# A change to a kernel

A Trainium2 kernel in Tile. Each change is traced through the code before it is run; then its result is given, and at the end why.

## The inputs

The reference program's inputs, by name, type and shape:

~~~text
x: float32 [6250, 64]
src: int32 [206250]
dst: int32 [206250]
edge_attr_64: float32 [206250, 64]
L0_gnn_W3: float32 [128, 64]
L0_gnn_b3: float32 [128]
L0_gnn_W4: float32 [64, 128]
L0_gnn_b4: float32 [64]
L2_gnn_mlp_w1: float32 [64, 64]
L2_gnn_mlp_b1: float32 [64]
L2_gnn_mlp_w2: float32 [64, 64]
L2_gnn_mlp_b2: float32 [64]
L2_gnn_Bw: float32 [64, 64]
L2_gnn_Bb: float32 [64]
L2_gnn_Cw: float32 [64, 64]
L2_gnn_Cb: float32 [64]
L2_gnn_pAw: float32 [64, 64]
L2_gnn_pAb: float32 [64]
L2_gnn_pBw: float32 [64, 64]
L2_gnn_pBb: float32 [64]
~~~

## The kernel

This version passes the check below. Parts that the changes do not touch are left out, as marked.

~~~python
from contextlib import ExitStack
import concourse.bass as bass
import concourse.tile as tile
from concourse import mybir
from concourse.masks import make_identity, make_lower_triangular
from concourse._compat import with_exitstack
F32 = mybir.dt.float32
BF16 = mybir.dt.bfloat16
FP16 = mybir.dt.float16
I32 = mybir.dt.int32
AF = mybir.ActivationFunctionType
OP = mybir.AluOpType
AX = mybir.AxisListType
P = 128
N = 6250
D = 64
NB = 49
NP = NB * P
CB = 7
NC = NB // CB
W = CB * P
E = 206250
J = 8
G = -(-E // (P * J))
EP = G * P * J
# ... lines 26 to 54 left out
):
    nc = tc.nc
    PSUM = bass.MemoryType.PSUM
    const = ctx.enter_context(tc.tile_pool(name="const", bufs=1))
    dram = ctx.enter_context(tc.tile_pool(name="dram", bufs=1, space=bass.MemoryType.DRAM))
    NA = NP * NP // L
    A = dram.tile([NA + P, L], F32, name="A")
    A_chunks = A[:NA, :].rearrange("(c p f) l -> c p (f l)", c=NC, p=P)
    lines = dram.tile([EP], I32, name="lines")
    sums = [dram.tile([NP + P, D], F32, name=f"sums{k}") for k in range(NT)]
    Vp_dram = dram.tile([NP, D], F32, name="Vp_dram")
    ident = const.tile([P, P], F32, name="ident")
# ... lines 67 to 76 left out
    eps = const.tile([P, 1], F32, name="eps")
# ... lines 78 to 80 left out
    X = const.tile([P, NB, D], F32, name="X")
    nc.scalar.dma_start(X, x.rearrange("(b p) f -> p b f", p=P))
    src_i = const.tile([P, G, J], I32, name="src_i")
    nc.sync.dma_start(src_i, src.rearrange("(g p j) -> p g j", p=P, j=J))
    dst_i = const.tile([P, G, J], I32, name="dst_i")
    nc.sync.dma_start(dst_i, dst.rearrange("(g p j) -> p g j", p=P, j=J))
    def column(v, copies, name):
        n = v.shape[0]
        t = const.tile([n * copies, 1], F32, name=name)
        for k in range(copies):
            nc.scalar.dma_start(t[k * n:(k + 1) * n, :], v.unsqueeze(1))
        return t
    def rows(v, name):
        t = const.tile([P, v.shape[0]], F32, name=name)
        nc.scalar.dma_start(t, v.partition_broadcast(P))
        return t
# ... lines 97 to 102 left out
    W3_sb = const.tile([P, D], F32, name="W3_sb")
    nc.scalar.dma_start(W3_sb, W3)
    W4_sb = const.tile([D, P], F32, name="W4_sb")
    nc.scalar.dma_start(W4_sb, W4)
    b3_c = column(b3, 1, "b3_c")
    b4_r = rows(b4, "b4_r")
# ... lines 109 to 127 left out
    W3T = const.tile([D, P], F32, name="W3T")
    W4T = const.tile([P, D], F32, name="W4T")
    deg_dst = const.tile([P, NB], F32, name="deg_dst")
# ... lines 131 to 139 left out
        ipool = ph.enter_context(tc.tile_pool(name="ipool", bufs=1))
# ... lines 141 to 174 left out
        nc.vector.scalar_tensor_tensor(line, s_lo, float(NB), s_hi, op0=OP.mult, op1=OP.add)
        nc.vector.scalar_tensor_tensor(line, chunk, float(NP - 1), line, op0=OP.mult, op1=OP.add)
        nc.vector.scalar_tensor_tensor(line, line, float(CB), d_hi, op0=OP.mult, op1=OP.add)
# ... lines 178 to 182 left out
        digits = {}
# ... lines 184 to 199 left out
            first = bw.tile([P, J, P], BF16, name="first")
            nc.vector.tensor_mul(first, eq, over_tiles)
            before = bw.tile([P, J], I32, name="before")
# ... lines 203 to 218 left out
                lo = bw.tile([P, J, P], BF16, name="lo")
                is_digit(lo, side + "_lo", g)
                hi = bw.tile([P, J, NB], BF16, name="hi")
# ... lines 222 to 227 left out
    node = ctx.enter_context(tc.tile_pool(name="node", bufs=1))
    stat = ctx.enter_context(tc.tile_pool(name="stat", bufs=2))
    def over_features(v, n=NB):
        return v.unsqueeze(2).to_broadcast([P, n, D])
    def over_blocks(v, n):
        return v.unsqueeze(1).to_broadcast([P, n, D])
    def inverse_root(deg, loops, name):
        t = node.tile([P, NB], F32, name=name)
        nc.vector.tensor_scalar(t, deg, float(loops), 1.0, op0=OP.add, op1=OP.max)
        nc.scalar.activation(t, t, AF.Sqrt)
        nc.vector.reciprocal(t, t)
        if not loops:
            some = stat.tile([P, NB], F32, name="some")
            nc.vector.tensor_scalar_min(some, deg, 1.0)
            nc.vector.tensor_mul(t, t, some)
        return t
    norm0 = inverse_root(deg_dst, 1, "norm0")
    norm1 = inverse_root(deg_src, 0, "norm1")
    norm3 = inverse_root(deg_dst, 0, "norm3")
    def normed(scale=None):
        m = stat.tile([P, NB], F32, name="m")
        nc.vector.tensor_reduce(m, X, axis=AX.X, op=OP.add)
        nc.vector.tensor_scalar_mul(m, m, 1.0 / D)
        H = node.tile([P, NB, D], F32, name="H")
        nc.vector.tensor_sub(H, X, over_features(m))
        q = node.tile([P, NB, D], F32, name="q")
        nc.vector.tensor_mul(q, H, H)
        v = stat.tile([P, NB], F32, name="v")
        nc.vector.tensor_reduce(v, q, axis=AX.X, op=OP.add)
        nc.scalar.activation(v, v, AF.Sqrt, bias=eps, scale=1.0 / D)
        nc.vector.reciprocal(v, v)
        nc.vector.scalar_tensor_tensor(H, H, 0.0, over_features(v), op0=OP.max, op1=OP.mult)
        if scale is None:
            return H, None
        U = node.tile([P, NB, D], F32, name="U", bufs=2)
        nc.vector.tensor_mul(U, H, over_features(scale))
        return H, U
    def blocks(c):
        return slice(c * CB, (c + 1) * CB)
    def to_features(pool, psum, t, c):
        p = psum.tile([D, W], F32, name="p_feat")
        for k in range(CB):
            nc.tensor.transpose(p[:, k * P:(k + 1) * P], t[:, c * CB + k, :], ident)
        o = pool.tile([D, W], F32, name="feat")
        nc.scalar.activation(o[:, :512], p[:, :512], AF.Copy)
        nc.vector.tensor_copy(o[:, 512:], p[:, 512:])
        return o
    def to_nodes(psum, t):
        p = psum.tile([P, CB, D], F32, name="p_node")
        for k in range(CB):
            nc.tensor.transpose(p[:, k, :], t[:, k * P:(k + 1) * P], ident[:D, :D])
        return p
# ... lines 280 to 287 left out
            p = psum.tile([D, 2, 512], F32, name="p_sum")
# ... lines 289 to 302 left out
            p = psum.tile([D, W], F32, name="p_sum")
# ... lines 304 to 306 left out
                    p_t = psum.tile([P, W], F32, name="p_t", bufs=2)
# ... lines 308 to 321 left out
    with ExitStack() as ph:
        apool = ph.enter_context(tc.tile_pool(name="apool", bufs=3))
        wpool = ph.enter_context(tc.tile_pool(name="wpool", bufs=2))
        H, U = normed(norm0)
        U2 = node.tile([P, NB, D], F32, name="U", bufs=2)
        with tc.tile_pool(name="ps0", bufs=1, space=PSUM) as psum:
            def hidden(c, y):
                z = wpool.tile([P, CB, D], F32, name="z")
                nc.vector.tensor_add(z, y, U[:, blocks(c), :])
                nc.vector.tensor_mul(z, z, over_features(norm0[:, blocks(c)], CB))
                zT = to_features(wpool, psum, z, 0)
                h = wpool.tile([P, W], F32, name="h")
                p_h = psum.tile([P, W], F32, name="p_h")
                for lo, hi in PIECES:
                    nc.tensor.matmul(p_h[:, lo:hi], W3T, zT[:, lo:hi], start=True, stop=True)
                    nc.scalar.activation(h[:, lo:hi], p_h[:, lo:hi], AF.Relu, bias=b3_c)
                p_v = psum.tile([P, CB, D], F32, name="p_node")
                for k in range(CB):
                    nc.tensor.matmul(p_v[:, k, :], h[:, k * P:(k + 1) * P], W4T,
                                     start=True, stop=True)
                nc.vector.tensor_mul(U2[:, blocks(c), :], p_v,
                                     over_features(norm0[:, blocks(c)], CB))
# ... lines 344 to 352 left out
        with tc.tile_pool(name="ps1", bufs=1, space=PSUM) as psum:
# ... lines 354 to 358 left out
        H, _ = normed()
        with tc.tile_pool(name="ps2", bufs=2, space=PSUM) as psum:
            for c in range(NC):
                hT = to_features(wpool, psum, H, c)
                aT = wpool.tile([D, W], F32, name="aT")
                for lo, hi in PIECES:
                    p_a = psum.tile([D, 512], F32, name="p_a")
# ... lines 366 to 368 left out
                p_v = psum.tile([P, CB, D], F32, name="p_v")
# ... lines 370 to 376 left out
    with ExitStack() as ph:
        mpool = ph.enter_context(tc.tile_pool(name="mpool", bufs=3))
        ps_a = ph.enter_context(tc.tile_pool(name="ps_a", bufs=1, space=PSUM))
        ps_b = ph.enter_context(tc.tile_pool(name="ps_b", bufs=2, space=PSUM))
        def fetch(g):
            v = mpool.tile([P, J, D], F32, name="v")
            for j in range(J):
                nc.gpsimd.indirect_dma_start(
                    out=v[:, j, :], out_offset=None, in_=Vp_dram[:, :],
                    in_offset=bass.IndirectOffsetOnAxis(ap=src_i[:, g, j:j + 1], axis=0))
            return v
        def messages(g, v):
# ... lines 389 to 426 left out
            first = mpool.tile([P, J, P], BF16, name="first")
            nc.vector.tensor_mul(first, eq, over_tiles)
            before = mpool.tile([P, J], I32, name="before")
# ... lines 430 to 438 left out
            for j in range(J):
                nc.gpsimd.indirect_dma_start(
                    out=sums[j % NT][:, :],
                    out_offset=bass.IndirectOffsetOnAxis(ap=idx[:, j:j + 1], axis=0),
# ... lines 443 to 448 left out
        total = node.tile([P, NB, D], F32, name="q")
# ... lines 450 to 464 left out
    with ExitStack() as ph:
        apool = ph.enter_context(tc.tile_pool(name="apool", bufs=3))
        wpool = ph.enter_context(tc.tile_pool(name="wpool", bufs=2))
        psum = ph.enter_context(tc.tile_pool(name="ps3", bufs=2, space=PSUM))
        H, U = normed(norm3)
        for layer in range(3):
            V = node.tile([P, NB, D], F32, name="U", bufs=2) if layer < 2 else None
            def propagated(c, y):
                z = wpool.tile([P, CB, D], F32, name="z")
                s3 = over_features(norm3[:, blocks(c)], CB)
                nc.vector.tensor_mul(z, y, s3)
                if V is not None:
                    nc.vector.tensor_mul(V[:, blocks(c), :], z, s3)
                h = H[:, blocks(c), :]
                nc.vector.tensor_add(h, h, z)
                if V is None:
                    o = X[:, blocks(c), :]
                    nc.vector.scalar_tensor_tensor(o, h, 0.25, o, op0=OP.mult, op1=OP.add)
                    lo, hi = c * W, min((c + 1) * W, N)
                    full = (hi - lo) // P
                    nc.sync.dma_start(
                        out[lo:lo + full * P, :].rearrange("(b p) f -> p b f", p=P),
                        o[:, :full, :])
                    if lo + full * P < hi:
                        nc.sync.dma_start(out[lo + full * P:hi, :], o[:hi - lo - full * P, full, :])
            gather(apool, wpool, psum, U, propagated)
            U = V
ET = mybir.EngineType
COUNT = mybir.dt.float8e4
K1 = EP // P
LOOK = 101
NS = K1 // LOOK * P
# ... lines 497 to 506 stand in the diff
def window(g):
    per = N / E
    lo = max(int(g * P * J * per) - DRIFT, 0) // QN
    hi = min(int((g + 1) * P * J * per) + DRIFT, NP - 1) // QN
    assert hi - lo < P // QN
    return lo
def halves(g):
    b, q = divmod(window(g), P // QN)
    return [(b, q, P // QN)] + [(b + 1, 0, q)] * (q > 0 and b + 1 < NB)
@with_exitstack
def fast(ctx, tc, bad, x, src, dst, edge_attr, W3, b3, W4, b4, w1, b1, w2, b2, Bw, Bb, Cw, Cb,
         pAw, pAb, pBw, pBb, out):
    nc = tc.nc
    PSUM = bass.MemoryType.PSUM
    const = ctx.enter_context(tc.tile_pool(name="const", bufs=1))
# ... lines 522 to 528 stand in the diff
    Vp_dram = dram.tile([NP, D], F32, name="Vp_dram")
    ident = const.tile([P, P], F32, name="ident")
    make_identity(nc, ident)
    ident_b = const.tile([P, P], BF16, name="ident_b")
    nc.vector.tensor_copy(ident_b, ident)
    twice = const.tile([P, D], F32, name="twice")
    nc.vector.tensor_add(twice, ident[:, :D], ident[:, D:])
    eps = const.tile([P, 1], F32, name="eps")
    nc.vector.memset(eps, EPS)
    def column(v, copies, name):
        n = v.shape[0]
        t = const.tile([n * copies, 1], F32, name=name)
        for k in range(copies):
            nc.scalar.dma_start(t[k * n:(k + 1) * n, :], v.unsqueeze(1))
        return t
    def rows(v, name):
        t = const.tile([P, v.shape[0]], F32, name=name)
        nc.scalar.dma_start(t, v.partition_broadcast(P))
        return t
    def diagonal(m, name, pool=const):
# ... lines 549 to 553 left out
    node = ctx.enter_context(tc.tile_pool(name="node", bufs=1, reuse_waits="tile"))
    stat = ctx.enter_context(tc.tile_pool(name="stat", bufs=2, reuse_waits="tile"))
    deg_dst = const.tile([P, NB], F32, name="deg_dst")
    missed = const.tile([P, 3], F32, name="missed")
    def blocks(c):
        return slice(c * CB, (c + 1) * CB)
    def over_features(v, n=CB):
        return v.unsqueeze(2).to_broadcast([P, n, D])
    def over_blocks(v, n):
        return v.unsqueeze(1).to_broadcast([P, n, D])
    def inverse_root(deg, loops, name):
        t = node.tile([P, NB], F32, name=name)
        nc.vector.tensor_scalar(t, deg, float(loops), 1.0, op0=OP.add, op1=OP.max)
        nc.scalar.activation(t, t, AF.Sqrt)
        nc.vector.reciprocal(t, t)
        if not loops:
            some = stat.tile([P, NB], F32, name="some")
            nc.vector.tensor_scalar_min(some, deg, 1.0)
            nc.vector.tensor_mul(t, t, some)
        return t
    def normed(h, X_c):
        m = stat.tile([P, CB], F32, name="m")
        nc.vector.tensor_reduce(m, X_c, axis=AX.X, op=OP.add)
        nc.vector.tensor_scalar_mul(m, m, 1.0 / D)
        nc.vector.tensor_sub(h, X_c, over_features(m))
        q = stat.tile([P, CB, D], F32, name="q")
        nc.vector.tensor_mul(q, h, h)
        v = stat.tile([P, CB], F32, name="v")
        nc.vector.tensor_reduce(v, q, axis=AX.X, op=OP.add)
        nc.scalar.activation(v, v, AF.Sqrt, bias=eps, scale=1.0 / D)
        nc.vector.reciprocal(v, v)
        nc.vector.scalar_tensor_tensor(h, h, 0.0, over_features(v), op0=OP.max, op1=OP.mult)
    def of_nodes(pool):
        return pool.tile([P, NB, 3, D], BF16, name="U3")
    def split(u, U3, c):
        u3 = U3[:, blocks(c), :, :]
        nc.scalar.activation(u3[:, :, 0, :], u, AF.Copy)
        r = stat.tile([P, CB, D], F32, name="r")
        nc.vector.tensor_sub(r, u, u3[:, :, 0, :])
        nc.scalar.activation(u3[:, :, 1, :], r, AF.Copy)
        nc.vector.tensor_sub(u3[:, :, 2, :], r, u3[:, :, 1, :])
    def add_whole(z, U3, c):
        u3 = U3[:, blocks(c), :, :]
        r = stat.tile([P, CB, D], F32, name="r")
        nc.vector.tensor_add(r, u3[:, :, 0, :], u3[:, :, 1, :])
        nc.vector.tensor_add(r, r, u3[:, :, 2, :])
        nc.vector.tensor_add(z, z, r)
    def to_features(pool, psum, t):
        o = pool.tile([D, W], F32, name="feat")
        for lo, hi in ((0, 4), (4, CB)):
            p = psum.tile([P, 512], F32, name="p_node")
            for k in range(lo, hi):
                nc.tensor.transpose(p[:D, (k - lo) * P:(k - lo + 1) * P], t[:, k, :], ident)
            nc.scalar.activation(o[:, lo * P:hi * P], p[:D, :(hi - lo) * P], AF.Copy)
        return o
    def to_nodes(psum, y, n):
        p = psum.tile([P, 512], F32, name="p_node").rearrange("p (b f) -> p b f", f=D)
        for k in range(n):
            nc.tensor.matmul(p[:, k, :], y[:, k * P:(k + 1) * P], twice, start=True, stop=True)
        return p[:, :n, :]
    def spread(p, U3, b, at_block, w, first=0, n=NB):
        for k in range(3):
            i = 3 * (b - first) + k
            half = i % 2
# ... lines 618 to 640 stand in the diff
            pair = dpool.tile([P, K1, 2], F32, name="pair")
            nc.vector.scalar_tensor_tensor(pair[:, :, 0], dst_i, float(NB), hi,
# ... lines 643 to 651 stand in the diff
        count = ipool.tile([P, 128, GQ], BF16, name="count")
        nc.gpsimd.iota(count, pattern=[[1, 128], [0, GQ]], base=0, channel_multiplier=0,
                       allow_small_or_imprecise_dtypes=True)
        turns = ipool.tile([P, 2 * NB, GQ], BF16, name="turns")
        nc.gpsimd.iota(turns, pattern=[[1, NB], [NB, 2], [0, GQ]], base=0, channel_multiplier=0,
                       allow_small_or_imprecise_dtypes=True)
        begin = ipool.tile([P, GC], F32, name="begin")
# ... lines 659 to 751 stand in the diff
                    for k in range(3):
                        less = rpool.tile([P, 9 * P], BF16, name="less", bufs=2)
# ... lines 754 to 851 stand in the diff
        nc.vector.tensor_mul(u, h, over_features(scale[:, blocks(c)]))
        split(u, U3, c)
    def gather(apool, wpool, psum, U3, then, beside=iter(())):
        zeros = wpool.tile([P, 6 * D], BF16, name="zeros", bufs=1)
        nc.vector.memset(zeros, 0.0)
        for c in range(NC):
            p = [psum.tile([P, 512], F32, name=f"p_acc{q}") for q in range(4)]
            for k in range(NC):
                t = apool.tile([P, CB, W], COUNT, name="piece")
                nc.sync.dma_start(t, A[c][:, blocks(k), :])
                for d in range(CB):
                    if k == 0 and d % 2 == 0:
                        nc.tensor.matmul(p[d // 2][:, :6 * D], ident_b, zeros,
                                         start=True, stop=False)
                    for b in range(CB):
                        nc.tensor.matmul(
                            p[d // 2][:, d % 2 * 3 * D:(d % 2 + 1) * 3 * D],
                            t[:, b, d * P:(d + 1) * P],
                            U3[:, k * CB + b, :, :].rearrange("p t f -> p (t f)"),
                            start=False, stop=(k == NC - 1 and b == CB - 1 and d in (1, 3, 5, 6)))
                for _ in range(2 - (c > 0 or k > 4)):
                    next(beside, None)
            z = wpool.tile([P, CB, D], F32, name="zg")
            for q in range(4):
                n = min(2, CB - 2 * q)
                nc.vector.tensor_reduce(
                    z[:, 2 * q:2 * q + n, :],
                    p[q][:, :n * 3 * D].rearrange("p (d t f) -> p d f t", t=3, f=D),
                    axis=AX.X, op=OP.add)
            then(c, z)
    def prepared(psum):
        cpool = apart.enter_context(tc.tile_pool(name="cpool", bufs=1, side="right", reuse_waits="tile"))
        before = ExitStack()
        tpool = before.enter_context(tc.tile_pool(name="tpool", bufs=1, side="right", reuse_waits="tile"))
# ... lines 886 to 889 left out
        BC = cpool.tile([P, 4 * D], F32, name="BC")
# ... lines 891 to 894 left out
        bias = tpool.tile([1, 4, 2, D], F32, name="bias")
# ... lines 896 to 902 left out
        GH = G // 2
# ... lines 904 to 907 left out
        def row(i):
            rows_i.append(tpool.tile([GH, P, J], I32, name="rows_i", bufs=2))
# ... lines 910 to 912 left out
        for _ in range(6):
# ... lines 914 to 949 left out
        nc.vector.tensor_scalar(off, rel, float(P), None, op0=OP.is_ge)
# ... lines 951 to 963 left out
        count = cpool.tile([P, P, J], BF16, name="count")
        nc.gpsimd.iota(count, pattern=[[1, P], [0, J]], base=0, channel_multiplier=0,
                       allow_small_or_imprecise_dtypes=True)
# ... lines 967 to 970 left out
    with ExitStack() as ph:
        wpool = ph.enter_context(tc.tile_pool(name="wpool", bufs=2, reuse_waits="tile"))
        values = []
        with tc.tile_pool(name="apool", bufs=7, reuse_waits="tile") as apool, \
                tc.tile_pool(name="ps1", bufs=1, space=PSUM, reuse_waits="tile") as psum:
# ... lines 976 to 988 left out
        U3 = values[0]
# ... lines 990 to 993 left out
        with tc.tile_pool(name="apool", bufs=8, reuse_waits="tile") as apool, \
                tc.tile_pool(name="ps2", bufs=1, space=PSUM, reuse_waits="tile") as psum:
            def turned(c, z):
# ... lines 997 to 1000 left out
                p_h = psum.tile([P, 512], F32, name="p_node")
# ... lines 1002 to 1007 left out
                p_a = psum.tile([P, 512], F32, name="p_a")
# ... lines 1009 to 1012 left out
                p_v = psum.tile([P, 8, D], F32, name="p_v")
# ... lines 1014 to 1024 left out
    late = ctx.enter_context(tc.tile_pool(name="late", bufs=1, reuse_waits="tile"))
    H = late.tile([P, NB, D], F32, name="H")
    U3 = of_nodes(node)
    part = ctx.enter_context(tc.tile_pool(name="part", bufs=1, reuse_waits="tile"))
    Y = part.tile([P, CS, CW], F32, name="Y")
    piece_pool = ctx.enter_context(tc.tile_pool(name="piece_pool", bufs=3, reuse_waits="tile"))
    with ExitStack() as ph:
        cpool, w1_d, w2_d, b1_c, b2_c, BC, BC_b, ones, src_g, lane, own, count = made.pop()
        mpool = ph.enter_context(tc.tile_pool(name="mpool", bufs=3, reuse_waits="tile"))
        ps_a = ph.enter_context(tc.tile_pool(name="ps_a", bufs=1, space=PSUM, reuse_waits="tile"))
# ... lines 1035 to 1064 left out
            p = ps_a.tile([P, 4, P], F32, name="p_sum", bufs=2)
# ... lines 1066 to 1070 left out
                junk = mpool.tile([P, 4 * P], BF16, name="junk", bufs=1)
# ... lines 1072 to 1078 left out
            p = ps_a.tile([P, 512], F32, name="p_sum", bufs=2)
# ... lines 1080 to 1101 left out
        read = []
# ... lines 1103 to 1129 left out
        of = [{} for _ in range(G)]
# ... lines 1131 to 1176 left out
            to = of[g]["to"] = mpool.tile([P, P, J], BF16, name="to")
# ... lines 1178 to 1243 left out
        with tc.manual_schedule(engines={ET.PE, ET.Activation, ET.DVE}):
# ... lines 1245 to 1260 left out
    with ExitStack() as ph:
        apool = ph.enter_context(tc.tile_pool(name="apool", bufs=6, reuse_waits="tile"))
        wpool = ph.enter_context(tc.tile_pool(name="wpool", bufs=2, reuse_waits="tile"))
        psum = ph.enter_context(tc.tile_pool(name="ps4", bufs=1, space=PSUM, reuse_waits="tile"))
        upool = ph.enter_context(tc.tile_pool(name="upool", bufs=1, reuse_waits="tile"))
# ... lines 1266 to 1295 left out
                    p = psum.tile([P, 512], F32, name="p_sum", bufs=2)
# ... lines 1297 to 1305 left out
    with tc.tile_pool(name="verdict", bufs=1) as verdict:
# ... lines 1307 to 1321 left out
    arrays, args = {}, []
# ... lines 1323 to 1335 left out
~~~

## The check

Each version is built for the chip and then run in the instruction-level simulator with its race detector on. The run must end, and the outputs must be finite and agree with the reference within bounds. A version can fail by a data race, a semaphore race, a deadlock, NaN or inf, wrong values, a read of memory that it has not written, or a refusal by the build. The simulator fills memory that was never written with NaN and refuses most reads of bytes that still belong to an earlier tile. Tile gives a tile its slot at its first write; tiles of one tag take their slots in the order in which the code first writes them, while other ready work may be reordered; a deadlock over slots is found when the kernel is built. The race detector takes semaphore waits and drains, with what follows from them, as order. Queue order serves between TensorE's matmuls and transposes, except in the row-tile case below; on another engine it does not order a compute instruction's write after an earlier compute instruction's read, whatever the distance. It also counts as data races, when nothing orders them, two engines on one PSUM bank and 32-partition quadrant, reads included; two matmuls from different row tiles of one tiling mode into one bank and quadrant; and two Pool instructions in which different Q7 cores both read or both write the same 16 partitions, the cores being counted from each operand's start partition. A wait on an engine's compute instruction covers its earlier compute instructions. Most reads of SBUF or PSUM bytes last written under another tensor's name are refused, padding included.

## Change 1, to the kernel above

~~~diff
--- before.py
+++ after.py
@@ -497,10 +497,11 @@
 SW = 128
 NG = NP // 2
 GC = -(-NG // P)
-GB = 16
+GB = 32
 GQ = 2
 CW = 448
 CS = NP // CW
+OF_CHUNK = ((0, 4), (4, CB))
 SG = 8
 QN = 32
 DRIFT = 32
@@ -522,7 +523,8 @@
     dram = ctx.enter_context(tc.tile_pool(name="dram", bufs=1, space=bass.MemoryType.DRAM))
     A = [dram.tile([P, NB, W], COUNT, name=f"A{c}") for c in range(NC)]
     def strip_of(s, bs):
-        return A[s // 2][:, bs, s % 2 * CW:(s % 2 + 1) * CW]
+        lo, hi = OF_CHUNK[s % 2]
+        return A[s // 2][:, bs, lo * P:hi * P]
     pairs = dram.tile([EP + 512, 2], F32, name="pairs")
     looks = dram.tile([NS], F32, name="looks")
     degs = dram.tile([GC * 2 * P], F32, name="degs")
@@ -618,23 +620,37 @@
             nc.tensor.matmul(p[half * D:(half + 1) * D, :w], U3[:, b, k, :], at_block,
                              start=(i < 2), stop=(i >= 3 * n - 2))
     X = node.tile([P, NB, D], F32, name="X")
-    nc.scalar.dma_start(X, x.rearrange("(b p) f -> p b f", p=P))
     apart = ctx.enter_context(ExitStack())
     early = ExitStack()
     early_pool = early.enter_context(tc.tile_pool(name="early_pool", bufs=1, reuse_waits="tile"))
-    with ExitStack() as ph:
+    def first_stage(ph):
         ipool = ph.enter_context(tc.tile_pool(name="ipool", bufs=1, reuse_waits="tile"))
-        with ExitStack() as first:
-            dpool = first.enter_context(tc.tile_pool(name="dpool", bufs=1, reuse_waits="tile"))
+        rpool = ph.enter_context(tc.tile_pool(name="rpool", bufs=3, reuse_waits="tile"))
+        spool = ph.enter_context(tc.tile_pool(name="spool", bufs=3, side="right", reuse_waits="tile"))
+        psum = ph.enter_context(tc.tile_pool(name="ps0", bufs=1, space=PSUM, reuse_waits="tile"))
+        WS = OF_CHUNK[0][1] * P
+        def new_strip():
+            return spool.tile([P, NB, WS], COUNT, name="strip")
+        near = new_strip().rearrange("p b w -> p (b w)")[:, :4 * NS].bitcast(F32)
+        with tc.tile_pool(name="dpool", bufs=1, reuse_waits="tile") as dpool:
+            none = dpool.tile([1, 2 * 512], F32, name="none")
+            nc.vector.memset(none, float(2 ** 22))
             dst_i = dpool.tile([P, K1], I32, name="dst_i")
             nc.sync.dma_start(dst_i, dst.rearrange("(p k) -> p k", p=P))
             src_i = dpool.tile([P, K1], I32, name="src_i")
-            nc.scalar.dma_start(src_i, src.rearrange("(p k) -> p k", p=P))
+            nc.sync.dma_start(src_i, src.rearrange("(p k) -> p k", p=P))
+            nc.scalar.dma_start(X, x.rearrange("(b p) f -> p b f", p=P))
             look = dpool.tile([P, NS // P], F32, name="look")
             nc.vector.tensor_scalar(
                 look, dst_i.rearrange("p (i l) -> p i l", l=LOOK)[:, :, 0], float(NB), None,
                 op0=OP.mult)
             nc.sync.dma_start(looks.rearrange("(p i) -> p i", p=P), look)
+            nc.sync.dma_start(near, looks.partition_broadcast(P))
+            assert EP - E < K1
+            beyond = dpool.tile([P, 1], F32, name="beyond")
+            nc.vector.tensor_scalar(beyond, ident[:, P - 1:P], float(2 ** 16), None, op0=OP.mult)
+            pads = dst_i[:, K1 - (EP - E):]
+            nc.vector.tensor_scalar(pads, pads, beyond, None, op0=OP.add)
             hi = dpool.tile([P, K1], I32, name="hi")
             nc.vector.tensor_scalar(hi, src_i, 7, None, op0=OP.logical_shift_right)
             nc.vector.tensor_scalar(src_i, src_i, P - 1, None, op0=OP.bitwise_and)
@@ -643,9 +659,16 @@
                                            op0=OP.mult, op1=OP.add)
             nc.vector.tensor_copy(pair[:, :, 1], src_i)
             nc.sync.dma_start(pairs[:EP, :].rearrange("(p k) t -> p k t", p=P), pair)
-            none = dpool.tile([1, 2 * (EP + 512 - E)], F32, name="none")
-            nc.vector.memset(none, float(2 ** 22))
-            nc.sync.dma_start(pairs[E:, :].rearrange("(o e) t -> o (e t)", o=1), none)
+            nc.sync.dma_start(pairs[EP:, :].rearrange("(o e) t -> o (e t)", o=1), none)
+        W3_sb = ipool.tile([P, P], F32, name="W3_sb")
+        for k in range(2):
+            nc.scalar.dma_start(W3_sb[:, k * D:(k + 1) * D], W3)
+        W4_sb = ipool.tile([D, P], F32, name="W4_sb")
+        nc.scalar.dma_start(W4_sb, W4)
+        b3_c = column(b3, 1, "b3_c")
+        b4_r = rows(b4, "b4_r")
+        W3T = const.tile([P, P], F32, name="W3T")
+        W4T = const.tile([P, D], F32, name="W4T")
         start_of = ipool.tile([P, GC], F32, name="start_of")
         nc.gpsimd.iota(start_of, pattern=[[2 * NB * P, GC]], base=0, channel_multiplier=2 * NB,
                        allow_small_or_imprecise_dtypes=True)
@@ -659,93 +682,125 @@
         begin_i = ipool.tile([P, GC], I32, name="begin_i")
         exact_i = ipool.tile([P, GC], I32, name="exact_i")
         junk = ipool.tile([P, P], F32, name="junk")
-        looked = ExitStack()
-        npool = looked.enter_context(tc.tile_pool(name="npool", bufs=1, reuse_waits="tile"))
-        near = npool.tile([P, NS], F32, name="near")
-        nc.sync.dma_start(near, looks.partition_broadcast(P))
-        for c0, c1 in ((0, 3), (3, 10), (10, GC)):
-            for c in range(c0, c1):
-                w = min(max(int(c * 2 * P * E / N / LOOK) - 22, 0), NS - SW)
-                nc.vector.tensor_scalar(junk, near[:, w:w + SW], start_of[:, c:c + 1],
-                                        float(w - 1), op0=OP.is_lt, op1=OP.add,
-                                        accum_out=begin[:, c:c + 1])
+        key = ipool.tile([P, 2, GC * P], BF16, name="key")
+        below = ipool.tile([P, 3, GC], F32, name="below")
+        opool = ph.enter_context(tc.tile_pool(name="opool", bufs=2, reuse_waits="tile"))
+        wpool = ph.enter_context(tc.tile_pool(name="wpool", bufs=1, reuse_waits="tile"))
+        H0 = of_nodes(early_pool).rearrange("p b t f -> p (b t f)").bitcast(F32)[
+            :, :NB * D].rearrange("p (b f) -> p b f", f=D)
+        parts = {}
+        def centred(c):
+            h, X_c = H0[:, blocks(c), :], X[:, blocks(c), :]
+            m = stat.tile([P, CB], F32, name="m")
+            nc.vector.tensor_reduce(m, X_c, axis=AX.X, op=OP.add)
+            nc.vector.tensor_scalar_mul(m, m, 1.0 / D)
+            nc.vector.tensor_sub(h, X_c, over_features(m))
+            parts["q", c] = stat.tile([P, CB, D], F32, name="q")
+            nc.scalar.activation(parts["q", c], h, AF.Square)
+        def deviation(c):
+            v = parts["v", c] = stat.tile([P, CB], F32, name="v")
+            nc.vector.tensor_reduce(v, parts.pop(("q", c)), axis=AX.X, op=OP.add)
+            nc.scalar.activation(v, v, AF.Sqrt, bias=eps, scale=1.0 / D)
+        def scaled(c):
+            h, v = H0[:, blocks(c), :], parts.pop(("v", c))
+            nc.vector.reciprocal(v, v)
+            nc.vector.scalar_tensor_tensor(h, h, 0.0, over_features(v), op0=OP.max, op1=OP.mult)
+        def scanned(c):
+            w = min(max(int(c * 2 * P * E / N / LOOK) - 22, 0), NS - SW)
+            nc.vector.tensor_scalar(junk, near[:, w:w + SW], start_of[:, c:c + 1],
+                                    float(w - 1), op0=OP.is_lt, op1=OP.add,
+                                    accum_out=begin[:, c:c + 1])
+        def begun_at(c0, c1):
             nc.vector.tensor_scalar(begin[:, c0:c1], begin[:, c0:c1], float(LOOK), 0.0,
                                     op0=OP.mult, op1=OP.max)
             nc.vector.tensor_copy(begin_i[:, c0:c1], begin[:, c0:c1])
-        looked.close()
-        rpool = ph.enter_context(tc.tile_pool(name="rpool", bufs=3, reuse_waits="tile"))
-        opool = ph.enter_context(tc.tile_pool(name="opool", bufs=2, reuse_waits="tile"))
-        spool = ph.enter_context(tc.tile_pool(name="spool", bufs=3, side="right", reuse_waits="tile"))
-        wpool = ph.enter_context(tc.tile_pool(name="wpool", bufs=1, reuse_waits="tile"))
-        key = ipool.tile([P, 2, GC * P], BF16, name="key")
-        below = ipool.tile([P, 3, GC], F32, name="below")
-        W3_sb = wpool.tile([P, D], F32, name="W3_sb")
-        nc.scalar.dma_start(W3_sb, W3)
-        W4_sb = wpool.tile([D, P], F32, name="W4_sb")
-        nc.scalar.dma_start(W4_sb, W4)
-        b3_c = column(b3, 1, "b3_c")
-        b4_r = rows(b4, "b4_r")
-        W3T = const.tile([D, P], F32, name="W3T")
-        W4T = const.tile([P, D], F32, name="W4T")
-        with ExitStack() as ps:
-            psum = ps.enter_context(tc.tile_pool(name="ps0", bufs=1, space=PSUM, reuse_waits="tile"))
-            p = psum.tile([P, SG, P], F32, name="p_a", bufs=2)
-            nc.tensor.transpose(p[:D, 0, :], W3_sb, ident)
-            nc.vector.tensor_copy(W3T, p[:D, 0, :])
-            p = psum.tile([P, SG, P], F32, name="p_a", bufs=2)
-            nc.tensor.transpose(p[:, 0, :D], W4_sb, ident[:D, :D])
-            nc.vector.tensor_copy(W4T, p[:, 0, :D])
-            H0 = ipool.tile([P, NB, D], F32, name="H0")
-            for c in range(NC):
-                normed(H0[:, blocks(c), :], X[:, blocks(c), :])
-            NQ = CW // 2 // GB
-            strips = {0: spool.tile([P, NB, CW], COUNT, name="strip")}
-            def build(s, q):
-                at = (s * CW // 2) + q * GB
-                lo = opool.tile([P, GB // GQ, 128, GQ], BF16, name="lo")
-                hd = opool.tile([P, GB // GQ, 2 * NB, GQ], BF16, name="hd")
-                for t, of, k in ((hd, turns, 0), (lo, count, 1)):
-                    nc.vector.tensor_tensor(
-                        t, of.unsqueeze(1).to_broadcast(t.shape),
-                        key[:, k, at:at + GB].rearrange("p (h j) -> p h j", j=GQ)
-                        .unsqueeze(2).to_broadcast(t.shape),
-                        op=OP.is_equal)
-                for r in range(GB // SG):
-                    p = psum.tile([P, SG, P], F32, name="p_a", bufs=2)
-                    for j in range(SG):
-                        g = r * SG + j
-                        nc.tensor.matmul(p[:, j, :2 * NB], lo[:, g // GQ, :, g % GQ],
-                                         hd[:, g // GQ, :, g % GQ], start=True, stop=True)
-                    col = 2 * (q * GB + r * SG)
-                    nc.scalar.activation(
-                        strips[s][:, :, col:col + 2 * SG].rearrange("p b (j l) -> p b j l", l=2),
-                        p[:, :, :2 * NB].rearrange("p j (b l) -> p b j l", l=2), AF.Copy,
-                        saturate=False)
-            for c in range(GC):
-                near2 = rpool.tile([P, LOOK, 2], F32, name="near2")
+        def portions(s):
+            lo, hi = OF_CHUNK[s % 2]
+            return (hi - lo) * P // 2 // (2 * SG)
+        strips = {}
+        def one_hots(s, q, n):
+            at = (s // 2 * W + OF_CHUNK[s % 2][0] * P) // 2 + q * 2 * SG
+            lo = opool.tile([P, GB // GQ, 128, GQ], BF16, name="lo")
+            hd = opool.tile([P, GB // GQ, 2 * NB, GQ], BF16, name="hd")
+            for t, of, k in ((hd, turns, 0), (lo, count, 1)):
+                t = t[:, :n * SG]
+                nc.vector.tensor_tensor(
+                    t, of.unsqueeze(1).to_broadcast(t.shape),
+                    key[:, k, at:at + n * 2 * SG].rearrange("p (h j) -> p h j", j=GQ)
+                    .unsqueeze(2).to_broadcast(t.shape),
+                    op=OP.is_equal)
+            return s, q, n, lo, hd
+        def placed(s, q, n, lo, hd):
+            if q == 0:
+                strips[s] = new_strip()
+            for r in range(2 * n):
+                p = psum.tile([P, SG, P], F32, name="p_a", bufs=2)
+                for j in range(SG):
+                    g = r * SG + j
+                    nc.tensor.matmul(p[:, j, :2 * NB], lo[:, g // GQ, :, g % GQ],
+                                     hd[:, g // GQ, :, g % GQ], start=True, stop=True)
+                col = 2 * (q * 2 + r) * SG
+                nc.scalar.activation(
+                    strips[s][:, :, col:col + 2 * SG].rearrange("p b (j l) -> p b j l", l=2),
+                    p[:, :, :2 * NB].rearrange("p j (b l) -> p b j l", l=2), AF.Copy,
+                    saturate=False)
+                if r % 2:
+                    if q + n == portions(s) and r == 2 * n - 1:
+                        lo_, hi_ = OF_CHUNK[s % 2]
+                        nc.sync.dma_start(strip_of(s, slice(0, NB)),
+                                          strips[s][:, :, :(hi_ - lo_) * P])
+                    yield
+        def whole(s, q):
+            for _ in placed(*one_hots(s, q, 1)):
+                pass
+        fill = [(0.4, scanned, c) for c in range(3, 10)] + [(0.3, begun_at, 3, 10)]
+        fill += [(0.4, scanned, c) for c in range(10, GC)] + [(0.3, begun_at, 10, GC)]
+        norms = []
+        for c in range(NC + 2):
+            norms += [(1.4, centred, c)] * (c < NC)
+            norms += [(0.6, deviation, c - 1)] * (0 <= c - 1 < NC)
+            norms += [(0.8, scaled, c - 2)] * (c >= 2)
+        for _, f, *args in norms[:3]:
+            f(*args)
+        fill += norms[3:]
+        for c in range(3):
+            scanned(c)
+        begun_at(0, 3)
+        near_of, run_of, digits_of, credit, singles = {}, {}, {}, 0.0, 0
+        for i in range(GC + 6):
+            if i < GC:
+                near_of[i] = rpool.tile([P, LOOK, 2], F32, name="near2")
                 nc.gpsimd.indirect_dma_start(
-                    out=near2.rearrange("p e t -> p (e t)"), out_offset=None, in_=pairs[:, :],
-                    in_offset=bass.IndirectOffsetOnAxis(ap=begin_i[:, c:c + 1], axis=0))
+                    out=near_of[i].rearrange("p e t -> p (e t)"), out_offset=None, in_=pairs[:, :],
+                    in_offset=bass.IndirectOffsetOnAxis(ap=begin_i[:, i:i + 1], axis=0))
+            if 0 <= i - 1 < GC:
+                c = i - 1
                 n = rpool.tile([P, 1], F32, name="n")
-                nc.vector.tensor_scalar(junk[:, :LOOK], near2[:, :, 0], start_of[:, c:c + 1], 0.0,
+                nc.vector.tensor_scalar(junk[:, :LOOK], near_of.pop(c)[:, :, 0],
+                                        start_of[:, c:c + 1], 0.0,
                                         op0=OP.is_lt, op1=OP.add, accum_out=n)
                 nc.vector.tensor_add(exact_i[:, c:c + 1], begin[:, c:c + 1], n)
-            for c in range(GC):
-                run = rpool.tile([P, P, 2], F32, name="run")
+            if 0 <= i - 2 < GC:
+                c = i - 2
+                run_of[c] = rpool.tile([P, P, 2], F32, name="run")
                 nc.gpsimd.indirect_dma_start(
-                    out=run.rearrange("p e t -> p (e t)"), out_offset=None, in_=pairs[:, :],
+                    out=run_of[c].rearrange("p e t -> p (e t)"), out_offset=None, in_=pairs[:, :],
                     in_offset=bass.IndirectOffsetOnAxis(ap=exact_i[:, c:c + 1], axis=0))
-                digits = rpool.tile([P, 2, P], BF16, name="digits")
+            if 0 <= i - 4 < GC:
+                c = i - 4
+                run = run_of.pop(c)
+                digits = digits_of[c] = rpool.tile([P, 2, P], BF16, name="digits")
                 nc.vector.tensor_scalar(digits[:, 0, :], run[:, :, 0], start_of[:, c:c + 1], None,
                                         op0=OP.subtract)
                 nc.scalar.activation(digits[:, 1, :], run[:, :, 1], AF.Copy)
+            if 0 <= i - 5 < GC:
+                c = i - 5
                 p = psum.tile([P, 1024], BF16, name="p_dig")
+                digits = digits_of.pop(c)
                 for k in range(2):
                     nc.tensor.transpose(p[:, k * P:(k + 1) * P], digits[:, k, :], ident_b)
                 nc.vector.tensor_copy(key[:, :, c * P:(c + 1) * P],
                                       p[:, :2 * P].rearrange("p (k s) -> p k s", k=2))
-                if 0 <= c - 3 < NQ:
-                    build(0, c - 3)
                 if c % 9 == 8 or c == GC - 1:
                     c0 = c // 9 * 9
                     p = psum.tile([P, 512], F32, name="p_node")
@@ -754,98 +809,151 @@
                         nc.vector.tensor_scalar(
                             less[:, :(c + 1 - c0) * P], key[:, 0, c0 * P:(c + 1) * P],
                             float(k * NB), None, op0=OP.is_lt)
-                        for i in range(c0, c + 1):
-                            nc.tensor.matmul(p[:, k * 9 + i - c0:k * 9 + i - c0 + 1],
-                                             less[:, (i - c0) * P:(i - c0 + 1) * P],
+                        for i_ in range(c0, c + 1):
+                            nc.tensor.matmul(p[:, k * 9 + i_ - c0:k * 9 + i_ - c0 + 1],
+                                             less[:, (i_ - c0) * P:(i_ - c0 + 1) * P],
                                              count[:, 1, 0:1], start=True, stop=True)
                     nc.vector.tensor_copy(
                         below[:, :, c0:c + 1],
                         p[:, :27].rearrange("p (k i) -> p k i", k=3)[:, :, :c + 1 - c0])
-            deg = ipool.tile([P, 2, GC], F32, name="deg")
-            nc.vector.tensor_sub(deg, below[:, 1:, :], below[:, :2, :])
-            nc.vector.tensor_reduce(missed[:, 0:1], deg.rearrange("p l c -> p (l c)"), axis=AX.X,
-                                    op=OP.add)
-            by_col = ipool.tile([GC, P, 2], F32, name="by_col")
-            p = psum.tile([P, 512], F32, name="p_node")
+            credit += 1.4
+            while credit > 0:
+                cost, f, *args = fill.pop(0) if fill else (2.0, whole, 0, singles)
+                singles += f is whole
+                f(*args)
+                credit -= cost
+        assert singles <= portions(0) and not fill
+        deg = ipool.tile([P, 2, GC], F32, name="deg")
+        nc.vector.tensor_sub(deg, below[:, 1:, :], below[:, :2, :])
+        nc.vector.tensor_reduce(missed[:, 0:1], deg.rearrange("p l c -> p (l c)"), axis=AX.X,
+                                op=OP.add)
+        by_col = ipool.tile([GC, P, 2], F32, name="by_col")
+        p = psum.tile([P, 512], F32, name="p_node")
+        for k in range(2):
+            nc.tensor.transpose(p[:GC, k * P:(k + 1) * P], deg[:, k, :], ident)
+        nc.vector.tensor_copy(by_col, p[:GC, :2 * P].rearrange("c (l p) -> c p l", l=2))
+        nc.sync.dma_start(degs.rearrange("(c e) -> c e", c=GC),
+                          by_col.rearrange("c p l -> c (p l)"))
+        by_block = ipool.tile([NB, P], F32, name="by_block")
+        nc.sync.dma_start(by_block, degs[:NP].rearrange("(b p) -> b p", p=P))
+        jobs = [(s, q) for s in range(CS) for q in range(portions(s))][singles:]
+        for _ in range(2 + len(jobs) % 2):
+            whole(*jobs.pop(0))
+        p = psum.tile([P, SG, P], F32, name="p_a", bufs=2)
+        nc.tensor.transpose(p[:, 0, :], W3_sb, ident)
+        nc.vector.tensor_copy(W3T, p[:, 0, :])
+        p = psum.tile([P, SG, P], F32, name="p_a", bufs=2)
+        nc.tensor.transpose(p[:, 0, :D], W4_sb, ident[:D, :D])
+        nc.vector.tensor_copy(W4T, p[:, 0, :D])
+        p = psum.tile([P, 512], F32, name="p_node")
+        nc.tensor.transpose(p[:, :NB], by_block, ident[:NB, :NB])
+        nc.vector.tensor_copy(deg_dst, p[:, :NB])
+        norm0 = inverse_root(deg_dst, 1, "norm0")
+        U3 = of_nodes(node)
+        zs = {}
+        units = [(c, d0, min(2, hi - d0), (c * CB + d0 + min(2, hi - d0)) * P // 2 // (2 * SG),
+                  2 * c + k)
+                 for c in range(NC) for k, (lo, hi) in enumerate(OF_CHUNK)
+                 for d0 in range(lo, hi, 2)]
+        finished = []
+        def convolve():
+            for c, d0, m, upto, s in units:
+                yield upto
+                lo = OF_CHUNK[s % 2][0]
+                if c not in zs:
+                    zs[c] = wpool.tile([P, CB, D], F32, name="z", bufs=2) if c < NC - 1 else \
+                        early_pool.tile([P, CB, D], F32, name="z")
+                at = c * CB + d0
+                p = psum.tile([P, 512], F32, name="p_sum", bufs=2)
+                nc.tensor.matmul(p[:, :m * 3 * D], ident_b,
+                                 U3[:, at:at + m, :, :].rearrange("p b t f -> p (b t f)"),
+                                 start=True, stop=False)
+                for b in range(NB):
+                    for d in range(m):
+                        nc.tensor.matmul(
+                            p[:, d * 3 * D:(d + 1) * 3 * D],
+                            strips[s][:, b, (d0 - lo + d) * P:(d0 - lo + d + 1) * P],
+                            U3[:, b, :, :].rearrange("p t f -> p (t f)"),
+                            start=False, stop=(b == NB - 1 and d == m - 1))
+                        if (b, d) != (NB - 1, m - 1):
+                            yield upto
+                nc.vector.tensor_reduce(
+                    zs[c][:, d0:d0 + m, :],
+                    p[:, :m * 3 * D].rearrange("p (d t f) -> p d f t", t=3, f=D),
+                    axis=AX.X, op=OP.add)
+                if d0 + m == CB:
+                    finished.append(c)
+        steps = convolve()
+        state = {"upto": next(steps), "done": 0}
+        total = NB * NB
+        def sums(n, built):
+            while n > 0 and state["upto"] <= built:
+                state["upto"] = next(steps, 10 ** 9)
+                state["done"] += 1
+                n -= 1
+        def hidden(c, wpool, psum):
+            z = zs[c]
+            nc.vector.tensor_mul(z, z, over_features(norm0[:, blocks(c)]))
+            yield
+            p_t = psum.tile([P, 512], F32, name="p_node")
+            for k in range(4):
+                b = min(2 * k, CB - 2)
+                nc.tensor.transpose(p_t[:, k * P:(k + 1) * P],
+                                    z[:, b:b + 2, :].rearrange("p b f -> p (b f)"), ident)
+            zT = wpool.tile([P, 512], F32, name="feat")
+            nc.scalar.activation(zT, p_t, AF.Copy)
+            yield
+            h = wpool.tile([P, 2, 512], F32, name="h")
             for k in range(2):
-                nc.tensor.transpose(p[:GC, k * P:(k + 1) * P], deg[:, k, :], ident)
-            nc.vector.tensor_copy(by_col, p[:GC, :2 * P].rearrange("c (l p) -> c p l", l=2))
-            nc.sync.dma_start(degs.rearrange("(c e) -> c e", c=GC),
-                              by_col.rearrange("c p l -> c (p l)"))
-            by_block = ipool.tile([NB, P], F32, name="by_block")
-            nc.sync.dma_start(by_block, degs[:NP].rearrange("(b p) -> b p", p=P))
-            p = psum.tile([P, 512], F32, name="p_node")
-            nc.tensor.transpose(p[:, :NB], by_block, ident[:NB, :NB])
-            nc.vector.tensor_copy(deg_dst, p[:, :NB])
-            norm0 = inverse_root(deg_dst, 1, "norm0")
-            norm3 = inverse_root(deg_dst, 0, "norm3")
-            U3 = of_nodes(node)
-            for c in range(NC):
-                u = wpool.tile([P, CB, D], F32, name="z", bufs=2)
-                nc.vector.tensor_mul(u, H0[:, blocks(c), :], over_features(norm0[:, blocks(c)]))
-                split(u, U3, c)
-            V3 = of_nodes(early_pool)
-            y = {}
-            def convolve(s, strip):
-                p = psum.tile([P, 512], F32, name="p_sum", bufs=2)
-                for q in range(NQ):
-                    for b in range(q * NB // NQ, (q + 1) * NB // NQ):
-                        if b == NB - 1:
-                            for d in range(s * CW // P, -(-(s + 1) * CW // P)):
-                                lo_, hi_ = max(d * P, s * CW), min((d + 1) * P, (s + 1) * CW)
-                                for k in range(3):
-                                    nc.tensor.matmul(
-                                        p[k % 2 * D:(k % 2 + 1) * D, lo_ - s * CW:hi_ - s * CW],
-                                        U3[:, d, k, :], ident_b[:, lo_ - d * P:hi_ - d * P],
-                                        start=False, stop=False)
-                        spread(p, U3, b, strip[:, b, :], CW)
+                p_h = psum.tile([P, 512], F32, name="p_node")
+                nc.tensor.matmul(p_h, W3T[k * D:(k + 1) * D, :], zT[k * D:(k + 1) * D, :],
+                                 start=True, stop=True)
+                nc.scalar.activation(h[:, k, :], p_h, AF.Relu, bias=b3_c)
+                yield
+            p_v = psum.tile([P, 512], F32, name="p_node").rearrange("p (b f) -> p b f", f=D)
+            for b in range(CB):
+                k, q = (b % 2, b // 2) if b < CB - 1 else (1, 3)
+                nc.tensor.matmul(p_v[:, b, :], h[:, k, q * P:(q + 1) * P], W4T,
+                                 start=True, stop=True)
+                if b == CB // 2:
                     yield
-                if s % 2 == 0:
-                    y[s // 2] = (wpool if s < CS - 2 else early_pool).tile([P, W], F32, name="y")
-                nc.scalar.activation(y[s // 2][:, s % 2 * CW:(s % 2 + 1) * CW], p[:, :CW], AF.Copy)
-            def hidden(c, wpool, psum):
-                z = wpool.tile([P, CB, D], F32, name="z", bufs=2)
-                nc.vector.tensor_mul(z, to_nodes(psum, y[c], CB),
-                                     over_features(norm0[:, blocks(c)]))
-                yield
-                zT = to_features(wpool, psum, z)
-                yield
-                h = wpool.tile([P, W], F32, name="h")
-                for lo_, hi_ in ((0, 512), (512, W)):
-                    p_h = psum.tile([P, 512], F32, name="p_node")
-                    nc.tensor.matmul(p_h[:, :hi_ - lo_], W3T, zT[:, lo_:hi_], start=True, stop=True)
-                    nc.scalar.activation(h[:, lo_:hi_], p_h[:, :hi_ - lo_], AF.Relu, bias=b3_c)
-                    yield
-                p_v = psum.tile([P, 512], F32, name="p_node").rearrange("p (b f) -> p b f", f=D)
-                for k in range(CB):
-                    nc.tensor.matmul(p_v[:, k, :], h[:, k * P:(k + 1) * P], W4T,
-                                     start=True, stop=True)
-                yield
-                u = wpool.tile([P, CB, D], F32, name="z", bufs=2)
-                nc.vector.tensor_mul(u, p_v[:, :CB, :], over_features(norm0[:, blocks(c)]))
-                split(u, V3, c)
-            beside = []
-            for s in range(CS):
-                if s:
-                    strips[s] = spool.tile([P, NB, CW], COUNT, name="strip")
-                strip = strips[s]
-                for q in range(NQ):
-                    if s:
-                        build(s, q)
-                    if s == 1 and q < NQ // 2:
-                        continue
-                    for steps in beside * (2 if s == 1 else 1):
-                        next(steps, None)
-                for steps in beside:
-                    for _ in steps:
-                        pass
-                nc.sync.dma_start(strip_of(s, slice(0, NB)), strip)
-                beside = [convolve(s, strip)]
-                if s and s % 2 == 0:
-                    beside.append(hidden(s // 2 - 1, wpool, psum))
-            for steps in beside:
-                for _ in steps:
-                    pass
+            nc.vector.tensor_mul(z, p_v[:, :CB, :], over_features(norm0[:, blocks(c)]))
+            yield
+            split(z, V3, c)
+        built = portions(0) * CS // 2 + portions(1) * CS // 2 - len(jobs)
+        ready = one_hots(*jobs[0], 2)
+        for c in range(NC):
+            u = wpool.tile([P, CB, D], F32, name="z", bufs=2)
+            nc.vector.tensor_mul(u, H0[:, blocks(c), :], over_features(norm0[:, blocks(c)]))
+            split(u, U3, c)
+            sums(2 * CB, built)
+        V3 = of_nodes(early_pool)
+        norm3 = inverse_root(deg_dst, 0, "norm3")
+        layers, at = [], 0
+        for k in range(0, len(jobs), 2):
+            coming = one_hots(*jobs[k + 2], 2) if k + 2 < len(jobs) else None
+            for _ in placed(*ready):
+                built += 1
+                at += 1
+                left = max(len(jobs) + 5 - at, 1)
+                sums(-(-(total - state["done"]) // left), built)
+                while finished and finished[0] < NC - 1:
+                    layers.append(hidden(finished.pop(0), wpool, psum))
+                if at % 3 == 0 and layers and next(layers[0], "end") == "end":
+                    layers.pop(0)
+            ready = coming
+        while state["done"] < total:
+            sums(14, built)
+            if layers and next(layers[0], "end") == "end":
+                layers.pop(0)
+        for steps_ in layers:
+            for _ in steps_:
+                pass
+        assert state["upto"] == 10 ** 9 and built == NP // 2 // (2 * SG)
+        return norm0, norm3, V3, b4_r, hidden
+    with ExitStack() as ph, tc.manual_schedule(
+            engines={ET.PE, ET.DVE, ET.Activation, ET.Pool}):
+        norm0, norm3, V3, b4_r, hidden = first_stage(ph)
     def normed_and_split(h, U3, c, scale):
         normed(h, X[:, blocks(c), :])
         u = stat.tile([P, CB, D], F32, name="u")
~~~

### Trace

1. The hunks, in order.
- Constants: `GB` 16 to 32, new `OF_CHUNK = ((0, 4), (4, CB))`.
- `strip_of`: strip s now covers 512 or 384 columns of `A[s // 2]`, not 448.
- Input stage: wrapped in `first_stage(ph)`; pools ipool, rpool, spool, ps0, dpool; `near` is a bitcast view of a strip tile; `none` shrinks to `[1, 1024]`; pads of `dst_i` get 65536 added.
- Weights: `W3_sb` and `W3T` become [P, P] and [P, P].
- Scan, norms and fetches: software-pipelined with `fill`, `near_of`, `run_of`, `digits_of`.
- Convolution: now node-major into `p_sum`, `hidden` takes pairs of blocks, all under `tc.manual_schedule` for PE, DVE, Activation and Pool.

2. Pads. EP = 202·1024 = 206848, E = 206250, EP−E = 598, K1 = 1616, so 598 < 1616 holds. The pads are the last 598 columns of partition 127. `ident[:, 127:128]` is 1 only at partition 127, so `beyond` is 65536 there and 0 elsewhere. Are the pad bytes written? The `dst` load covers all EP elements, as before. The key becomes at least 65536·49 = 3.2M; real keys stay below 6272·49 = 307328. The largest start is 2·49·128·24 + 98·127, about 313600, so the pads compare as beyond. The sum is below 2^24. In `look`, the pads are read before the addition: 1616/101 = 16 looks per partition, NS = 2048. Looks at padded edges use the raw padded dst, as the old code did. `tensor_scalar` writes `pads` in place with an fp32 scalar on int32: 65536 plus a small value is exact.

3. Digits from pads. `run[:, :, 0] - start` gives about 3.2M in BF16, which matches no turn. 2^22 for rows past EP does the same. `run[:, :, 1]` of a pad is src & 127, harmless. The `pairs[EP:]` rows are 512 by 2 = 1024 floats, equal to `none`. Every row of `pairs` is therefore written.

4. `near`: 4·NS = 8192 elements of a 1-byte strip with 49·512 = 25088 bytes; as F32 this is 2048. Shape [P, 2048] fits `looks`. `new_strip()` occupies one of three slots. Last reader: `scanned(24)` in `fill`. Later strips take the two other slots, and strip 2 takes the third (placed after the first slots release in rotation). Strip 2 needs `near`'s slot if slots rotate: near, s0, s1, then s2 reuses near's slot. The scans are all issued before s2, since `assert ... not fill` holds before `jobs`. Is a read through a rearranged bitcast view tracked? It is the same tile, and H0 uses the same form.

5. `fill` budget. Costs: scans 7·0.4 + 0.3 + 15·0.4 + 0.3 = 9.4. Norms total 7·(1.4+0.6+0.8) = 19.6; the first three entries are centred(0), centred(1), deviation(0), at 3.4; 16.2 remain. The fill totals 25.6. GC: NG = 3136, GC = 25, so 31 trips supply 43.4. Trips 0 onward: scanning finishes at 9.4 credit, near trip 6. `begun_at(3, 10)` ends at 3.1 credit, in trip 2 (credit 4.2). Fetch i = 3 in trip 3 reads `begin_i[:, 3]`, written. `begun_at(10, GC)` ends at 9.4: trip 6 accumulates 9.8. Fetch 10 is at trip 10. Both close.

6. Fill end at 25.6: trip 18 supplies cumulative 26.6. Whole jobs cost 2.0. Remaining credit 43.4 − 25.6 = 17.8, so 9 singles, started while credit > 0. Exact sum: entries after 25.6 + 2k while below 43.4, k = 0..8, so 9 singles. `portions(0)` = 4·128/2/16 = 16, so 9 ≤ 16. Single q reads key columns q·16..q·16+15. First single is in trip 18; key columns of chunk 13 are already written. The last single q = 8 reads to 144, chunk 1. These are written.

7. Norm order. c = 0: centred 0; c = 1: centred 1, deviation 0; c = 2: centred 2, deviation 1, scaled 0. The `q` and `v` tags have bufs=2. Allocation of q for centred(2) needs q(0) released by deviation(0), already issued. `v` for deviation(2) at c = 3 precedes scaled(1) by order: c = 3 runs centred 3, deviation 2, scaled 1. v(0) was released at scaled(0) in c = 2. Closes. For centred(3), q(1) was read at c = 2 by deviation(1). Closes. `m` is consumed at once.

8. rpool tags with bufs=3. `near2`: fetch i, read at i+1; two live. `run`: i−2 fetched, read at i−4. Within trip i, `run_of[i-2]` is first written before `run_of[i-4]` is read: live are i−4, i−3, i−2, three. The slot of i−5 was read in the earlier trip. `digits`: two live. `n`: fresh. These close. Manual Pool order has the fetches in code order, each `run` fetch waiting on `exact_i`. Fetch run(c) at trip c+2 needs exact_i(c), computed at trip c+1. No cycle.

9. PSUM in ps0: `p_a` [P, 8, 128] F32 is 4 KiB, two banks, twice: 4. `p_dig` 1024 BF16: 1. `p_node`: 1. `p_sum` twice: 2. Total 8 banks. Matmul output `p[:, j, :98]` stays in one bank. Tag `p_node` in the `less` step: bank rewritten after the copy. Fine.

10. `opool`: `lo` is 32·128·2 = 8192 B, `hd` is 32·98·2 = 6272 B; two buffers make 28928 B, against 14464 before. `t[:, :n * SG]`: for n = 1, 8 of 16 h rows, h·GQ = 16 columns. `placed` uses 2n rounds of 8 matmuls: g to 15 gives g//2 = 7. For n = 2, 32 columns, 4 rounds. Matches.
 Jobs pairing: portions are 16 and 12, total 7·28 = 196 = 3136/16. After 9 singles, 187 remain; 2 + 1 are taken: q = 9, 10, 11; 184 remain. The pairs begin at strip 0 q = 12; 4 left in strip 0, even; strips have 16 or 12, so no pair straddles.

11. Space per partition, in bytes. The const pool is partly left out: ident 512, ident_b 256, twice 256, W3T 512, W4T 256, b4_r 256, small ones; about 2.5 KiB plus left-out lines. node: X 12544, U3 49·192·2 = 18816, norms at most 600: about 31 KiB. stat: q, r, u (1792 each, twice) 10752, plus small. early_pool: U3 18816 plus z 1792. ipool: count 512, turns 392, key 2·3200·2 = 12800, below and deg 500, junk 512, by_col 1024, by_block 512, W3_sb 512, W4_sb 512: about 17.5 KiB. H0 (12544) left ipool. rpool: near2 808·3, run 1024·3, digits 512·3, less 2304·2: 11640 bytes. spool 3·25088 = 75264. opool 28928. wpool: z 3584, feat 2048, h 4096. Sum: 2560+31960+11000+20608+17500+11640+75264+28928+9728 = 209188, about 204.3 KiB. The limit is about 208 KiB, about 212,800.

12. That is within 5 KiB, so add the rest. Padding may raise small tiles to 32 bytes each. Left-out const lines cannot be counted. dpool stage: dst_i, src_i, hi 6464 each, pair 12928, none 4096, look 64: 36.5 KiB, with opool and wpool not yet open (38656 bytes), so it fits in the same region. The sum leaves about 3,600 bytes on these terms. The old version: strips 3·21952 = 65856, opool 14464, H0 12544, y 7168, z 3584, feat and h 7168, near 8192 closed. The total is 2560+31960+11000+(18816+3584)+(17500+12544)+11640+65856+14464+17920 = 207844. The new one is about 1.3 KiB more, so the total cannot be formed to the byte and no refusal is shown.

13. early_pool tags: H0 is the first `U3` tile of `early_pool`, bufs=1; `V3 = of_nodes(early_pool)` has the same tag. Its first write is in `split(z, V3, c)`, after the loop reading H0 has been issued. Slots are by first write. Good. In early_pool the last z (c = 6) is tag z, surviving ph. `hidden(6)` runs outside, with `zs` closed over; `finished` keeps 6. The outer left-out lines call `hidden` and use `y` or `norm0` there; the signature (c, wpool, psum) is unchanged and the diff leaves those lines alone. They advance a generator, in lines left out.

14. `hidden` blocks. k = 0..3: b = 0, 2, 4, 5. Transpose of [P, 2·64] puts features of b on rows 0–63, b+1 on 64–127. For b ≤ 5: half b%2, quarter b//2; b = 6: half 1, quarter 3 (from start 5), right. W3T: transpose of W3_sb [P, two copies] gives W3T duplicated on both halves. Matmul k = 1 uses lhsT and rhs both at partition 64: row tile 64. Two matmuls of different row tiles write `p_h`, separate `p_node` tiles with one slot, so the second waits for the ACT read. No collision. b3_c is [P, 1]. Outside, `p_node` tag in the later ps1 has [P, 512] use as well.

15. ps1 beside hidden(6): needs bank p_node; unchanged tag. `wpool` there gains `h` [P, 2, 512] 4096 instead of 3584, and `feat` 2048 instead of 3584: smaller in total. The old `z` of hidden is gone from it.

16. Convolution order. units: strip s covers blocks 0–3 or 4–6 in pairs (0,2), (2,2), (4,2), (6,1). `upto` for (0,0): 2·128/2/16 = 16? 2·128/32 = 8. But `upto` = 8 refers to all 49 source rows of columns 0–255, built in portions 0–7. Correct. `built` initially 196 − 184 = 12. Total steps: 49·49 = 2401; yields per unit: 1 + (49m − 1) = 49m. Sum 49·49; final next returns 10**9 after 2401 calls. Good. The identity matmul writes `p_sum` with start=True over m·192 columns, then accumulates. m·3·D = 384 ≤ 512. Flags good; the `stop` follows.

17. Does matmul zero region or self-term agree? U3 own term added by ident_b. lhsT = strip [src row, dst 128], rhs U3: FP8 with BF16, as `gather` does with piece and U3. Orientation matches gather.

18. Strip slots, a deadlock question under manual order: strip s+3 first written when its first portion is placed must wait for strip s's readers and its DMA. In manual order, are convolution reads of strip s issued before? Near is tile 0, s0 tile 1, s1 tile 2, s2 reuses near, s3 reuses s0. s3 begins at built = 16+12+16 = 44. By then strip 0's sums need to be issued: units with 98+98 = 196 steps. At start, 7·14 = 98 steps with built = 12: unit 0 (upto 8) consumes 98 calls; the 98th sets upto to 16, done 98. At at = 1: left = 184+5−1 = 188, (2401−98)/188 = 12.25, 13 per portion. Built 13, 14, 15 blocked; at 16 run 13 calls each. built 16 to 43 gives 28 · about 13 = 364, but unit 2 (upto 24) limits: units 0,1 finish after 98 more, 8 portions, built 23. Strip 0 is finished before 44. Its last reader is PE, issued earlier. Closes.

19. Later: s4 (built 72 start) reuses s1's slot. s1 units: (4,2) upto 24, (6,1) upto 28; 147 steps. From built 24, 13 a portion: done about built 36. s5 at 88 reuses s2 (columns to 44), 196 steps with upto 36, 44: done about built 52. The pace of 12.25 to 13 per portion, average needed 196/16 = 12.25 and 147/12 = 12.25, stays level. Blocked calls raise later pace. Final state: `while done < total: sums(14, built)` with built = 196 = all upto. Good. Both assertions hold: NP/2/16 = 196.

20. Is `one_hots` one pair ahead a slot cycle? opool bufs=2: `ready` and `coming`. one_hots(k+2) writes slot of the pair at k−2, whose matmuls were issued in the prior placed. Singles complete in order. For the initial `ready`, after whole(...), fine. `placed` is fully drained by `for _`. DVE waits PE only on earlier issued work.

21. DVE order versus `p_sum`: a unit's reduce is issued after its last matmul, since the call resumes past the yield. Next unit's p_sum uses the other slot. `p_node` in hidden: a layer holds p_node across yields: p_t read at once; p_v across yields to `tensor_mul`. Only `layers[0]` advances, so no second p_node interleaves. z of wpool bufs=2: u tiles share tag z with zs. zs[c] for c < 6 is kept until split in hidden(c). u(6) is read when `split(u, U3, 6)` is issued. But zs[0]'s first write, the unit-0 reduce, comes at call 99, while 98 calls occur in the u loop; the reduce comes after. The tile() is called earlier, yet the slot is taken at first write. zs[2] first write needs zs[0] released: hidden(0) takes 6 yields, 7 nexts at every 3 portions, 21 portions. Chunk 0 finishes near built 35; hidden(0) done near 54. zs[2]'s first reduce is after 5·98 + ... = 784 steps, built about 70. Closes, and each later chunk has 28 portions for 21.

22. But the U3 dependency in the u loop: `sums(14)` after split(c = 0) issues matmuls b = 0..6 and the identity for blocks 0–1, then next c gives b = 7..13. Call 1 was `next(steps)`, yielding before any instruction. The first call of `sums` issues the identity plus b0,d0; 14 calls reach b = 6, d = 1. Blocks 0–6 are written by split(0). With c = 6, call 98 issues (48, 1), the reduce and the next upto. Correct: no read ahead of a write.

23. Race points. `junk` is written by consecutive DVE scans; Tile syncs. `none` memset is early, its DMA late: dpool closes afterwards with tracked release. The `near` broadcast reads `looks` from DRAM after its write: DRAM tiles are tracked. The removed `looked` pool only bounded `near`. `X` load is on the ACT queue, read by `centred` after tracking.

24. `saturate=False`, `AF.Square` and partition-64 operands are legal; `centred` uses both DVE inputs at partition 0. W3T slices are one-input loads. Pool carries indirect DMAs and iotas in manual order; the iotas come before the fetches. Manual order with `make_identity` earlier is outside the block. GPSIMD touches no PSUM.

25. Weighing. Computation, slots and order all close in the printed lines. The riskiest new accesses are the `H0` view over the `U3` tag of `early_pool`, closed by the full `split(u, U3, c)` loop issued before V3's first write, and `strips[3]` over strip 0, closed by the `upto` pace. The space sum near 204 KiB, with left-out const lines, is the remaining doubt. The forecast is a pass.

Verdict before the run: it passes the check (chance of passing: 72 in 100).

### Result

The version passed the check.

## Why change 1 passed

A near version read memory that it had not written, or went out of bounds:

~~~text
RuntimeError: Attempt to read data for sbuf tensor U3_1139 (id: 197) accessed memory that's uninitialized
~~~

From that version to this one:

~~~diff
--- before.py
+++ after.py
@@ -927,5 +927,5 @@
             nc.vector.tensor_mul(u, H0[:, blocks(c), :], over_features(norm0[:, blocks(c)]))
             split(u, U3, c)
-            sums(2 * CB + (c == 0), built)
+            sums(2 * CB, built)
         V3 = of_nodes(early_pool)
         norm3 = inverse_root(deg_dst, 0, "norm3")
~~~

The easiest place to break is the loop over `c` that writes `U3` with `split(u, U3, c)` and at once issues convolution matmuls reading it with `sums(2 * CB, built)`. The priming `next(steps)` stops before any instruction. Unit 0 has `m` = 2, so calls 1 to 14 issue the identity matmul and (b, d) from (0, 0) to (6, 1). They read exactly blocks 0 to 6, which `split` has just written. Each later trip adds 14 calls and 7 blocks. Call 98, in the last trip, issues (48, 1) and the reduce, then sets `upto` to 16 with `built` at 12.

The near version had `sums(2 * CB + (c == 0), built)`. Its fifteenth call issues (7, 0), which reads block 7 of `U3` before `split(u, U3, 1)` is written in the code. The trips for `c` from 1 to 5 also stay one call ahead, for instance (14, 0) before block 14; in the last trip `upto` = 16 stops the calls at 98. The message names `U3_1139` as uninitialized, which fits; that block 7 is the first such read is likely, since the message gives no block. The deciding rule, from the check and the message, is that a read issued ahead of its tile's first write of those bytes finds bytes that are unwritten or still belong to an earlier tile. `tc.manual_schedule` covers PE, DVE and Activation here.

On a chip. No chip run of this version is shown, and a pass in the simulator leaves that open.

The trace in hindsight. The forecast was right. Step 22 decided it, counting calls against blocks. Step 12 is false: "y 7168"; `y` in `wpool` had one slot of 3584 bytes, so its old sum is 204260, and the new one is 4928 bytes larger, not "about 1.3 KiB more". Its "36.5 KiB" for dpool is also off: the listed tiles make 36480 bytes, 35.6 KiB. Step 19 is false: "s4 (built 72 start)" and "s5 at 88"; with portions 16, 12, 16, 12 they start at 56 and 72, still after about 36 and 52. Step 21 is false: "the unit-0 reduce comes at call 99"; it comes at call 98, after the last `split`. The pass settles the space doubt of steps 11 and 12, which rested on left-out const lines, and the slot doubts of steps 18 to 21. Steps 13 and 15 rested on left-out outer lines.

To carry over. When a generator's matmuls are interleaved with the loop that writes their operand, count the calls per trip, including the priming `next`, and check that the highest block read is one that the trip has already written.
